# A change to a kernel

A Trainium2 kernel in raw Bass. Each change is traced through the code before it is run; then its result is given, and at the end why.

## The inputs

From the reference program:

~~~python
kernel_name = 'mk_seq_preln_d2_jaxref_r8_2b0eb3'
~~~

The reference program's inputs, by name, type and shape:

~~~text
L0_attn_x: float32 [4, 1024, 128]
L0_attn_ln1_g: float32 [128]
L0_attn_ln1_b: float32 [128]
L0_attn_Wq: float32 [128, 1024]
L0_attn_bq: float32 [1024]
L0_attn_Wk: float32 [128, 1024]
L0_attn_bk: float32 [1024]
L0_attn_Wv: float32 [128, 1024]
L0_attn_bv: float32 [1024]
L0_attn_Wg: float32 [128, 1024]
L0_attn_bg: float32 [1024]
L0_attn_decay_logit: float32 [16]
L0_attn_Wo: float32 [1024, 128]
L0_attn_bo: float32 [128]
L0_attn_ln2_g: float32 [128]
L0_attn_ln2_b: float32 [128]
L0_attn_W1: float32 [128, 512]
L0_attn_b1: float32 [512]
L0_attn_W2: float32 [512, 128]
L0_attn_b2: float32 [128]
L0_ffn_Wg: float32 [128, 16]
L0_ffn_bg: float32 [16]
L0_ffn_bias: float32 [16]
L0_ffn_W1: float32 [16, 128, 256]
L0_ffn_b1: float32 [16, 256]
L0_ffn_W2: float32 [16, 256, 128]
L0_ffn_b2: float32 [16, 128]
L1_attn_Wq: float32 [128, 128]
L1_attn_bq: float32 [128]
L1_attn_Wk: float32 [128, 128]
L1_attn_bk: float32 [128]
L1_attn_Wv: float32 [128, 128]
L1_attn_bv: float32 [128]
L1_attn_Wo: float32 [128, 128]
L1_attn_bo: float32 [128]
L1_ffn_Wq: float32 [128, 128]
L1_ffn_bq: float32 [128]
L1_ffn_Wk: float32 [128, 128]
L1_ffn_bk: float32 [128]
L1_ffn_Wv: float32 [128, 128]
L1_ffn_bv: float32 [128]
L1_ffn_Wo: float32 [128, 128]
L1_ffn_bo: float32 [128]
L1_ffn_Wg: float32 [128, 8]
L1_ffn_bg: float32 [8]
L1_ffn_W1: float32 [8, 128, 512]
L1_ffn_b1: float32 [8, 512]
L1_ffn_W2: float32 [8, 512, 128]
L1_ffn_b2: float32 [8, 128]
L1_ffn_g1: float32 [128]
L1_ffn_be1: float32 [128]
L1_ffn_g2: float32 [128]
L1_ffn_be2: float32 [128]
~~~

## The kernel

This version passes the check below. Parts that the changes do not touch are left out, as marked.

~~~python
import numpy as np
import concourse.bass as bass
from concourse import mybir
from contextlib import ExitStack, contextmanager
F32 = mybir.dt.float32
F32R = mybir.dt.float32r
U32 = mybir.dt.uint32
BF16 = mybir.dt.bfloat16
ALU = mybir.AluOpType
ACT = mybir.ActivationFunctionType
AX = mybir.AxisListType
B, L, D = 4, 1024, 128
P = 128
NT = L // P
HALF = 512
NH = L // HALF
TPH = HALF // P
CH = 16 * 64 // P
FF = 512 // P
# ... lines 20 to 29 left out
PAIRS = 3
ROTS = 3
RESTS = 4
LATE = 2
# ... lines 34 to 36 left out
COLS, at = {}, 0
# ... lines 38 to 43 left out
NCOLS = at
ROWS = {name: i for i, name in enumerate(("bo", "b2", "att0_bv", "att0_bo", "att1_bv", "att1_bo",
                                          "g1", "be1", "g2", "be2"))}
GATES = {name: i for i, name in enumerate(("moe0_bg", "moe0_bias", "moe1_bg"))}
FIRST_LOADS = 12
# ... lines 49 to 51 left out
CONSTS, at = {}, 0
# ... lines 53 to 58 left out
def stage(nc, *names):
    with ExitStack() as ctx:
        sems = [ctx.enter_context(nc.semaphore(n)) for n in names]
# ... lines 62 to 78 left out
def norm_vector(dve, t, sems, src, dst, twice=None, row_gain=None, row_shift=None):
    step, var_ready, std_ready, tile_ready = sems[:4]
    link = chain(dve, step)
    ways = 1 if twice is None else 2
    var, std, rstd, tmp = (t[k][:, 0:ways, :] for k in ("var", "std", "rstd", "tmp"))
    for i in range(NT):
        last = dve.bn_stats(t["stats"][:, i, :], src[:, i, :])
    link(last)
    for i in range(NT):
        last = dve.bn_aggr(t["mv"][:, i, :], t["stats"][:, i, :])
    link(last)
    last = dve.tensor_scalar(t["var"][:, 0, :], t["mv"][:, :, 1], EPS, None, ALU.add)
    if twice is not None:
        last = dve.tensor_scalar(t["var"][:, 1, :], t["mv"][:, :, 1], 1 + EPS, EPS * EPS, ALU.mult, ALU.add)
# ... lines 93 to 99 left out
    for way, to in ((1, twice), (0, dst)):
# ... lines 101 to 107 left out
    if row_gain is not None:
        link(last)
        link(dve.tensor_tensor(dst[:, :, :], dst[:, :, :], row_gain, ALU.mult))
        dve.tensor_tensor(dst[:, :, :], dst[:, :, :], row_shift, ALU.add).then_inc(tile_ready, NT)
# ... lines 112 to 114 left out
def norm_scalar_copy(act, t, sems, dst_t, gain=None, shift=None, bank0=0):
    turned, y_copied = sems[4:6]
    for h in range(NH):
        act.wait_ge(turned, TPH * (h + 1))
        out, bank = dst_t[:, h * HALF:(h + 1) * HALF], t["psum"][:, bank0 + h, :]
        if gain is None:
            act.activation(out, bank, ACT.Copy).then_inc(y_copied, 1)
        else:
            act.activation(out, bank, ACT.Identity, scale=gain, bias=shift).then_inc(y_copied, 1)
def norm_tensor(pe, t, sems, dst, bank0=0):
    for i in range(NT):
        pe.wait_ge(sems[3], i + 1)
        pe.transpose(t["psum"][:, bank0 + i // TPH, (i % TPH) * P:(i % TPH + 1) * P], dst[:, i, :],
                     t["ident"][:, :]).then_inc(sems[4], 1)
# ... lines 129 to 138 left out
def norm_steps(dve, t, link, sems, nth, src, dst):
    var_ready, std_ready, tile_ready = sems
    var, std, rstd, tmp = (t[k][:, 0:1, :] for k in ("var", "std", "rstd", "tmp"))
    for i in range(NT):
        last = dve.bn_stats(t["stats"][:, i, :], src[:, i, :])
    link(last)
    for i in range(NT):
        last = dve.bn_aggr(t["mv"][:, i, :], t["stats"][:, i, :])
    link(last)
    dve.tensor_scalar(t["var"][:, 0, :], t["mv"][:, :, 1], EPS, None, ALU.add).then_inc(var_ready, 1)
    dve.wait_ge(std_ready, nth + 1)
    link(dve.reciprocal(rstd, std))
    link(dve.tensor_tensor(tmp, rstd, rstd, ALU.mult))
    link(dve.tensor_tensor(tmp, tmp, var, ALU.mult))
    link(dve.tensor_scalar(tmp, tmp, -0.5, 1.5, ALU.mult, ALU.add))
    link(dve.tensor_tensor(rstd, rstd, tmp, ALU.mult))
    for i in range(NT):
        dve.tensor_scalar(dst[:, i, :], src[:, i, :], t["mv"][:, i, 0:1], t["rstd"][:, 0, i:i + 1],
# ... lines 157 to 165 stand in the diff
            for i in range(4):
                dve.wait_ge(w_high, i + 1)
                dve.tensor_tensor(w.low[:, i, :], t["ffh"][:, i, :], w.high[:, i, :].bitcast(F32),
                                  ALU.subtract)
            take_low_inputs(dve, t, high)
        @block.scalar
        def _(act):
            norm_scalar_root(act, t, sems, 2)
            act.wait_ge(t["weights_loaded"], 16 * 4)
            for i in range(4):
                act.activation(w.high[:, i, :], t["ffh"][:, i, :], ACT.Copy).then_inc(w_high, 1)
            norm_scalar_copy(act, t, sems, t["y_f"], t["col"]("ln1_g"), t["col"]("ln1_b"))
            split_inputs(act, t, sems, high)
        @block.tensor
        def _(pe):
            norm_tensor(pe, t, sems, t["yn"])
def recurrence(nc, t, w, x, x2):
    units = [(b, c, h) for b in range(B) for c in range(CH) for h in range(NH)]
    NB, LAG, BANKS, T_BANK, OUT = 4, 3, 5, 5, 6
    UB = CH * NH
    psum, col = t["psum"], t["col"]
    with stage(nc, "step", "var_ready", "std_ready", "scales_ready", "tile_ready", "turned", "y_copied", "high", "low", "x_ready",
               "proj_done", "act_used", "dve_used", "scanned", "gated", "out_done", "x_added", "x_summed") as \
            (block, step, var_ready, std_ready, scales_ready, tile_ready, turned, y_copied, high, low, x_ready,
             proj_done, act_used, dve_used, scanned, gated, out_done, x_added, x_summed):
        @block.tensor
        def _(pe):
            def project(u):
# ... lines 194 to 196 left out
                for i, m in enumerate((2, 1, 3, 0)):
                    n = 4 * u + i
                    if n >= BANKS:
                        u0, i0 = divmod(n - BANKS, 4)
                        pe.wait_ge(dve_used if i0 % 2 else act_used, 2 * u0 + i0 // 2 + 1)
                    for k, (a, y) in enumerate(((w.high, "y_high"), (w.high, "y_low"), (w.low, "y_high"))):
                        last = pe.matmul(psum[:, n % BANKS, :], a[:, m, c * P:(c + 1) * P],
                                         t[y][b % 2][:, h * HALF:(h + 1) * HALF], start=(k == 0), stop=(k == 2))
# ... lines 205 to 210 stand in the diff
                for i in range(TPH):
                    last = pe.matmul(psum[:, OUT + h, i * P:(i + 1) * P], t["gated"][:, u % NB, i * P:(i + 1) * P],
# ... lines 213 to 224 stand in the diff
                    project(u)
# ... lines 226 to 231 stand in the diff
        def _(act):
            def root(b):
                act.wait_ge(var_ready, b)
                act.activation(t["std"][:, :, :], t["var"][:, :, :], ACT.Sqrt).then_inc(std_ready, 1)
            def normalise(b, at):
                way = at // NH
                if at == 0:
                    act.wait_ge(scales_ready, b)
                for i in range(at % NH * TPH, (at % NH + 1) * TPH):
                    to, done = (x2[b], x_ready) if way else (t["yn"], tile_ready)
                    act.activation(to[:, i, :], x[b][:, i, :], ACT.Identity, scale=t["rstd"][:, 1 - way, i:i + 1],
                                   bias=t["shift"][:, 1 - way, i:i + 1]).then_inc(done, 1)
            def copy_turned(b, half):
                s = slice(half * HALF, (half + 1) * HALF)
                act.wait_ge(turned, NH * (b - 1) + half + 1)
                if b > 1:
                    act.wait_ge(low, NH * (b - 2) + half + 1)
                act.activation(t["y_f"][:, s], psum[:, T_BANK, :], ACT.Identity, scale=col("ln1_g"), bias=col("ln1_b"))\
                    .then_inc(y_copied, 1)
                act.wait_ge(y_copied, NH * (b - 1) + half + 1)
                if b > 1:
                    act.wait_ge(proj_done, 4 * UB * (b - 1))
                act.activation(t["y_high"][b % 2][:, s], t["y_f"][:, s], ACT.Copy).then_inc(high, 1)
            for u, (b, c, h) in enumerate(units):
                act.wait_ge(proj_done, 4 * u + 1)
                if u >= 2:
                    act.wait_ge(dve_used, 2 * (u - 2) + 1)
                act.activation(t["v"][:, u % 2, :], psum[:, 4 * u % BANKS, :], ACT.Identity,
                               bias=col("bv", c)).then_inc(act_used, 1)
                act.wait_ge(proj_done, 4 * u + 3)
                if u >= 2:
# ... lines 263 to 268 stand in the diff
                    if u % UB in (5, 6, 7, 8):
                        normalise(b + 1, u % UB - 5)
                    if u % UB in (9, 11):
                        copy_turned(b + 1, (u % UB - 9) // 2)
        @block.vector
# ... lines 274 to 282 stand in the diff
                        last = dve.bn_aggr(t["mv"][:, i, :], t["stats"][:, i, :])
                    link(last)
                    dve.tensor_scalar(t["var"][:, 0, :], t["mv"][:, :, 1], EPS, None, ALU.add)
                    dve.tensor_scalar(t["var"][:, 1, :], t["mv"][:, :, 1], 1 + EPS, EPS * EPS, ALU.mult, ALU.add)\
                        .then_inc(var_ready, 1)
                elif at == 4:
                    var, std, rstd, tmp = (t[k][:, :, :] for k in ("var", "std", "rstd", "tmp"))
                    dve.wait_ge(std_ready, b)
                    link(dve.reciprocal(rstd, std))
                    link(dve.tensor_tensor(tmp, rstd, rstd, ALU.mult))
                    link(dve.tensor_tensor(tmp, tmp, var, ALU.mult))
                    link(dve.tensor_scalar(tmp, tmp, -0.5, 1.5, ALU.mult, ALU.add))
                    link(dve.tensor_tensor(rstd, rstd, tmp, ALU.mult))
# ... lines 296 to 298 left out
                    link(dve.scalar_tensor_tensor(t["shift"][:, 0, :], means, -1.0, t["rstd"][:, 0, :], ALU.mult, ALU.mult))
                    dve.scalar_tensor_tensor(t["shift"][:, 1, :], means, -1.0, t["rstd"][:, 1, :], ALU.mult, ALU.mult)\
                        .then_inc(scales_ready, 1)
            def sum_up(b):
                dve.wait_ge(x_added, b + 1)
                for h in range(NH):
                    dve.wait_ge(out_done, UB * (b + 1) - NH + h + 1)
                    s = slice(h * TPH, (h + 1) * TPH)
                    dve.scalar_tensor_tensor(x2[b][:, s, :], psum[:, OUT + h, :].rearrange("p (a d) -> p a d", d=D),
                                             64 ** -0.5, x2[b][:, s, :], ALU.mult, ALU.add).then_inc(x_summed, 1)
            for u, (b, c, h) in enumerate(units):
                dve.wait_ge(proj_done, 4 * u + 2)
                dve.wait_ge(act_used, 2 * u + 1)
                dve.scalar_tensor_tensor(t["kv"][:, u % 2, :], psum[:, (4 * u + 1) % BANKS, :], col("bk", c),
# ... lines 313 to 318 left out
                start = t["state"][:, (u - 1) % 2, HALF - 1:HALF] if h else 0.0
                dve.tensor_tensor_scan(t["state"][:, u % 2, :], t["decay"][:, c:c + 1].to_broadcast([P, HALF]),
                                       t["kv"][:, u % 2, :], start, ALU.mult, ALU.add).then_inc(scanned, 1)
                dve.wait_ge(proj_done, 4 * u + 4)
                dve.wait_ge(act_used, 2 * u + 2)
                dve.scalar_tensor_tensor(t["qg"][:, u % 2, :], psum[:, (4 * u + 3) % BANKS, :], col("bq", c),
# ... lines 325 to 335 stand in the diff
                    half = (u % UB - 12) // 2
                    s = slice(half * HALF, (half + 1) * HALF)
                    pool.wait_ge(high, NH * b + half + 1)
                    pool.tensor_tensor(t["y_low"][(b + 1) % 2][:, s], t["y_f"][:, s],
                                       t["y_high"][(b + 1) % 2][:, s].bitcast(F32), ALU.subtract).then_inc(low, 1)
                pool.wait_ge(scanned, u + 1)
                pool.wait_ge(dve_used, 2 * u + 2)
                if u >= NB:
                    pool.wait_ge(out_done, u - NB + 1)
                pool.tensor_tensor(t["gated"][:, u % NB, :], t["state"][:, u % 2, :], t["qg"][:, u % 2, :],
                                   ALU.mult).then_inc(gated, 1)
                if b + 1 < B and u % UB == 10:
                    pool.wait_ge(x_ready, NT * (b + 1))
                    pool.tensor_tensor(x2[b + 1], x2[b + 1], t["row"]("bo"), ALU.add).then_inc(x_added, 1)
def feed_forward(nc, t, w, x, x2):
    psum, col = t["psum"], t["col"]
    NF, T_BANK, OUT = FF * NH, 4, 6
    with stage(nc, "step", "var_ready", "std_ready", "tile_ready", "turned", "y_copied", "hidden", "gelued", "out_done",
               "b2_added", "x_added", "x_summed") as \
            (block, step, var_ready, std_ready, tile_ready, turned, y_copied, hidden, gelued, out_done,
             b2_added, x_added, x_summed):
        @block.tensor
# ... lines 358 to 366 stand in the diff
                for n in range(NF):
# ... lines 368 to 374 stand in the diff
                pe.wait_ge(gelued, NF * (b + 1))
                for i in range(NT):
                    if b and i % TPH == 0:
                        pe.wait_ge(x_summed, NH * (b - 1) + i // TPH + 1)
                    for f in range(FF):
                        last = pe.matmul(psum[:, OUT + i // TPH, (i % TPH) * P:(i % TPH + 1) * P],
# ... lines 381 to 387 stand in the diff
                    turn(b + 1)
                down(b)
# ... lines 390 to 406 stand in the diff
                for n in range(NF):
                    f, h = n // NH, n % NH
                    act.wait_ge(hidden, NF * b + n + 1)
                    if b and f == 0:
                        act.wait_ge(out_done, NT * (b - 1) + TPH * (h + 1))
                    act.activation(t["ffh"][:, f, h * HALF:(h + 1) * HALF], psum[:, n % 4, :], ACT.Gelu,
                                   bias=col("b1", f)).then_inc(gelued, 1)
                if b + 1 < B:
                    copy_turned(b + 1)
        @block.gpsimd
        def _(pool):
            for b in range(B):
                pool.tensor_tensor(x[b], x[b], t["row"]("b2"), ALU.add).then_inc(b2_added, 1)
                pool.wait_ge(b2_added, b + 1)
                pool.tensor_tensor(x[b], x[b], x2[b], ALU.add).then_inc(x_added, 1)
        @block.vector
# ... lines 423 to 432 stand in the diff
                dve.wait_ge(x_added, b + 1)
                for h in range(NH):
                    dve.wait_ge(out_done, NT * b + TPH * (h + 1))
                    s = slice(h * TPH, (h + 1) * TPH)
                    dve.tensor_tensor(x[b][:, s, :], psum[:, OUT + h, :].rearrange("p (a d) -> p a d", d=D),
                                      x[b][:, s, :], ALU.add).then_inc(x_summed, 1)
def pick_two(dve, link, t, layer, E, to_exp, exped):
    lg, mx, ix, sel, wt, tmp = (t[k] for k in ("lg", "mx8", "ix8", "sel", "wt", "tmp2"))
    L3 = [P, B * NT, E]
    if layer:
        link(dve.tensor_reduce(tmp[:, :, 0], lg[:, :, :], AX.X, ALU.max))
        dve.tensor_tensor(lg[:, :, :], lg[:, :, :], tmp[:, :, 0:1].to_broadcast(L3), ALU.subtract).then_inc(to_exp, 1)
# ... lines 445 to 449 left out
        last = dve.max(mx[:, i, :], lg[:, i, :])
    link(last)
    for i in range(B * NT):
        last = dve.max_index(ix[:, i, :], mx[:, i, :], lg[:, i, :])
# ... lines 454 to 459 left out
    else:
        dve.tensor_tensor(tmp[:, :, 0], mx[:, :, 1], mx[:, :, 0], ALU.subtract).then_inc(to_exp, 1)
# ... lines 462 to 466 left out
    psum, T, TE = t["psum"], B * NT, B * NT * E
# ... lines 468 to 474 left out
        def _(act):
            act.wait_ge(to_exp, 1)
            if layer:
                act.activation(lg[:, :, :], lg[:, :, :], ACT.Exp).then_inc(exped, 1)
            else:
                act.activation(t["tmp2"][:, :, 1], t["tmp2"][:, :, 0], ACT.Exp).then_inc(exped, 1)
        @block.tensor
        def _(pe):
            pe.wait_ge(both_ready, 1)
            both_flat = both[:, :, :].rearrange("p t e -> p (t e)")
            pe.matmul(psum[:, 0, 0:TE], t["before"][:, :], both_flat, start=True, stop=True)
            pe.matmul(psum[:, 1, 0:TE], t["ones"][:, :], both_flat, start=True, stop=True).then_inc(counted, 1)
# ... lines 487 to 524 left out
    psum, T = t["psum"], B * NT
# ... lines 526 to 549 left out
        def _(pe):
            for n in range(pairs):
                if n % G == 0:
                    pe.wait_ge(lo_ready, n // G + 1)
                pe.wait_ge(hi_ready, n + 1)
                last = pe.matmul(psum[:, 2, 0:tiles], t["lo_hot"][:, (n // G) % 2, n % G, :],
                                 t["hi_hot"][:, n % (2 * G), 0:tiles], start=(n == 0), stop=(n == pairs - 1))
                last.then_inc(used, 1)
def expert_tiles(nc, t, layer, tiles, F, func):
    psum, W1, W2, B1 = t["psum"], 0, F * P, 2 * F * P
    B2 = B1 + F
    NX, NST = PLACES, 3
    with stage(nc, "staged", "turned", "x_ready", "hidden", "activated", "y_done", "y_ready",
# ... lines 563 to 568 left out
        def _(pool):
            pool.wait_ge(t["n_stored"], 16 * B * (layer + 1))
            for i in range(tiles):
                if i >= NX:
                    pool.wait_ge(turned, i - NX + 1)
                pool.indirect_dma_start(t["x_in"][:, i % NX, :], None, t["n_rows"],
                                        bass.IndirectOffsetOnAxis(ap=t["token_of"][:, i:i + 1], axis=0))\
                    .then_inc(gathered[i % NX], 16)
        @block.sync
        def _(sp):
            for i in range(tiles):
                sp.wait_ge(y_ready, i + 1)
                sp.dma_start(t["answers"][i * P:(i + 1) * P, :], t["y_out"][:, i % NX, :]).then_inc(stored[i % NX], 16)
            for i in range(tiles - NX, tiles):
                sp.wait_ge(stored[i % NX], 16 * (i // NX + 1))
        @block.tensor
        def _(pe):
            def turn(i):
                pe.wait_ge(gathered[i % NX], gathers[i % NX] + 16 * (i // NX + 1))
                if i >= 2:
                    pe.wait_ge(x_ready, i - 1)
                pe.transpose(psum[:, i % 2, 0:P], t["x_in"][:, i % NX, :], t["ident"][:, :]).then_inc(turned, 1)
# ... lines 591 to 617 left out
        def _(act):
            for i in range(tiles):
                act.wait_ge(hidden, i + 1)
                if i >= 2:
                    act.wait_ge(y_done, i - 1)
                for f in range(F):
                    act.activation(t["hid"][:, i % 2, f, :], psum[:, 2 + i % 2, f * P:(f + 1) * P], func,
                                   bias=t["stage"][:, i % NST, B1 + f:B1 + f + 1]).then_inc(activated, 1)
# ... lines 626 to 673 left out
def gate_logits(nc, t, w, layer, E, x, n):
    psum, src = t["psum"], (x, n)[layer]
    with stage(nc, "step", "var_ready", "std_ready", "tile_ready", "scaled", "shifted", "turned", "y_copied", "done",
               "added") as (block, step, var_ready, std_ready, tile_ready, scaled, shifted, turned, y_copied, done, added):
        @block.sync
        def _(sp):
            for b in range(B):
                if layer:
                    sp.wait_ge(shifted, b + 1)
                else:
                    sp.wait_ge(tile_ready, NT * (b + 1))
                sp.dma_start(t["n_rows"][b * L:(b + 1) * L, :].rearrange("(i p) d -> p i d", p=P), n[b])\
                    .then_inc(t["n_stored"], 16)
        if layer:
            @block.gpsimd
            def _(pool):
                for b in range(B):
                    pool.wait_ge(tile_ready, NT * (b + 1))
                    pool.tensor_tensor(n[b], n[b], t["row"]("g1"), ALU.mult).then_inc(scaled, 1)
                    pool.wait_ge(scaled, b + 1)
                    pool.tensor_tensor(n[b], n[b], t["row"]("be1"), ALU.add).then_inc(shifted, 1)
        @block.scalar
        def _(act):
            def root(b):
                act.wait_ge(var_ready, b + 1)
                act.activation(t["std"][:, b % 2, :], t["var"][:, b % 2, :], ACT.Sqrt).then_inc(std_ready, 1)
            root(0)
            for b in range(B):
                if b + 1 < B:
                    root(b + 1)
                for h in range(NH):
                    act.wait_ge(turned, NT * b + TPH * (h + 1))
                    if b:
                        act.wait_ge(done, NH * (b - 1) + h + 1)
                    act.activation(t["y_t"][:, h * HALF:(h + 1) * HALF], psum[:, 2 * (b % 2) + h, :], ACT.Copy)\
                        .then_inc(y_copied, 1)
        @block.tensor
        def _(pe):
            def turn(b):
                for i in range(NT):
                    if b >= 2 and i % TPH == 0:
                        pe.wait_ge(y_copied, NH * (b - 2) + i // TPH + 1)
                    if not layer:
                        pe.wait_ge(tile_ready, NT * b + i + 1)
                    elif i == 0:
                        pe.wait_ge(shifted, b + 1)
                    pe.transpose(psum[:, 2 * (b % 2) + i // TPH, (i % TPH) * P:(i % TPH + 1) * P], n[b][:, i, :],
                                 t["ident"][:, :]).then_inc(turned, 1)
# ... lines 722 to 736 left out
        def _(dve):
            link = chain(dve, step)
            stats, mv, rstd, tmp = (t[k] for k in ("stats", "mv_all", "rstd", "tmp"))
# ... lines 740 to 774 left out
def finish(nc, t, x, n):
    xn, x2 = t["xn"], t["x2"]
    with stage(nc, "mixed", "step", "var_ready", "std_ready", "normed", "added") as \
            (block, mixed, step, var_ready, std_ready, normed, added):
        @block.sync
        def _(sp):
            for b in range(B):
                for h in range(NH):
                    sp.wait_ge(added, NH * b + h + 1)
                    sp.dma_start(t["out_v"][b, :, h * TPH:(h + 1) * TPH, :], x[b](h * TPH, TPH))\
                        .then_inc(t["out_stored"], 16)
            sp.wait_ge(t["out_stored"], 16 * NH * B)
        @block.gpsimd
        def _(pool):
            for b in range(B):
                if b >= 2:
                    pool.wait_ge(mixed, 2 * NT * (b - 1))
                fetch(pool, t, b)
        @block.scalar
        def _(act):
            for b in range(B):
                act.wait_ge(var_ready, b + 1)
                act.activation(t["std"][:, 0:1, :], t["var"][:, 0:1, :], ACT.Sqrt).then_inc(std_ready, 1)
        @block.vector
        def _(dve):
            link = chain(dve, step)
            for b in range(B):
                wait_for_fetch(dve, t, 1, b)
                combine(dve, t, b, mixed, lambda i, n: xn[:, i:i + n, :], n[b], 2 * NT * b)
                norm_steps(dve, t, link, (var_ready, std_ready, normed), b, xn, x2)
                dve.wait_ge(normed, NT * (b + 1))
                link(dve.tensor_tensor(x2[:, :, :], x2[:, :, :], t["row"]("g2"), ALU.mult))
                link(dve.tensor_tensor(x2[:, :, :], x2[:, :, :], t["row"]("be2"), ALU.add))
                for h in range(NH):
                    dve.tensor_tensor(x[b](h * TPH, TPH), x[b](h * TPH, TPH), x2[:, h * TPH:(h + 1) * TPH, :],
                                      ALU.add).then_inc(added, 1)
def wait_for_pair(eng, t, layer, pair):
    uses = len(range(pair % PAIRS, 2 * B, PAIRS))
    eng.wait_ge(t["pair_stored"][pair % PAIRS], 16 * len(TERMS) * (layer * uses + pair // PAIRS + 1))
# ... lines 814 to 822 left out
def wait_for_group(eng, t, layer, g):
    eng.wait_ge(t["group_loaded"][g % NKF], 16 * 2 * GH * (GROUPS // NKF * layer + g // NKF + 1))
def attention_inputs(nc, t, w, layer, a):
    psum, col = t["psum"], t["col"]
    wq, wk, wqr, wkr, wv, wo = w.att[layer]
    jobs = [(b, k, h) for b in range(B) for k in range(2) for h in range(NH)]
    JB = 2 * NH
    T_BANK, V_BANK = 6, 4
    def after(b):
        return layer == 0 and b == 1
# ... lines 833 to 841 stand in the diff
                if term[k] == piece:
                    eng.dma_start(t["parts"][b, k, :, i * DH:(i + 1) * DH, :], a["pieces"][piece][:, pair % PAIRS, :])\
                        .then_inc(t["pair_stored"][pair % PAIRS], 16)
        @block.sync
        def _(sp):
            sp.dma_start(t["cos"][:, :], a["cos_in"]).then_inc(loaded, 16)
            sp.dma_start(t["sin"][:, :], a["sin_in"]).then_inc(loaded, 16)
            if layer == 0:
                sp.wait_ge(row_set, 2)
                for b in range(B):
                    for k in range(2):
                        sp.dma_start(t["parts"][b, k, :, len(TERMS) * DH:, :],
                                     a["pieces"][k][0:HEADS, 0:1, :].to_broadcast([HEADS, FIXED, L]))\
                            .then_inc(rows_stored, 16)
# ... lines 856 to 862 stand in the diff
                        sp.wait_ge(cleared, 2)
                    load_group(sp, t, layer, a, 0)
        @block.tensor
        def _(pe):
            def turn(b):
                for i in range(NT):
                    if b and i % TPH == 0:
                        pe.wait_ge(y_copied, NH * (b - 1) + i // TPH + 1)
                    pe.wait_ge(tile_ready, NT * b + i + 1)
                    pe.transpose(psum[:, T_BANK + i // TPH, (i % TPH) * P:(i % TPH + 1) * P], a["norm"][b](i, 1)
                                 .rearrange("p a d -> p (a d)"), t["ident"][:, :]).then_inc(turned, 1)
            def project(b, ks):
                y = a["y"][b % 2]
                for n in range(JB * b, JB * (b + 1)):
                    _, k, h = jobs[n]
                    if k not in ks:
                        continue
                    if n >= 2:
                        pe.wait_ge(rot_used, n - 1)
                    pe.wait_ge(y_copied, NH * b + h + 1)
                    for i, m in enumerate(((wq, wqr), (wk, wkr))[k]):
                        pe.matmul(psum[:, 2 * (n % 2) + i, :], m, y[:, h * HALF:(h + 1) * HALF],
                                  start=True, stop=True).then_inc(proj_done, 1)
            def values(b):
                y = a["y"][b % 2]
                for i in range(NT):
                    h = i // TPH
                    if b and i % TPH == 0:
                        pe.wait_ge(v_used, NH * (b - 1) + h + 1)
                    last = pe.matmul(psum[:, V_BANK + h, (i % TPH) * P:(i % TPH + 1) * P], y[:, i * P:(i + 1) * P],
                                     wv, start=True, stop=True)
                    if i % TPH == TPH - 1:
                        last.then_inc(v_done, 1)
            turn(0)
            for b in range(B):
                project(b, (0,))
                if b + 1 < B and not after(b + 1):
                    turn(b + 1)
                project(b, (1,))
                values(b)
                if after(b + 1):
                    turn(b + 1)
        def take_rest(eng, n):
            b, k, h = jobs[n]
# ... lines 907 to 913 stand in the diff
            b, k, h = jobs[n]
# ... lines 915 to 921 stand in the diff
            def norm(b):
                if layer == 0:
                    wait_for_fetch(dve, t, 0, b)
                    combine(dve, t, b, mixed, a["x"][b], a["x"][b], 2 * NT * b)
                var, std, rstd, tmp = (t[k][:, 0, :] for k in ("var", "std", "rstd", "tmp"))
                for i in range(NT):
                    last = dve.bn_stats(t["stats"][:, i, :], a["x"][b](i, 1).rearrange("p a d -> p (a d)"))
                link(last)
                for i in range(NT):
                    last = dve.bn_aggr(t["mv"][:, i, :], t["stats"][:, i, :])
                link(last)
                dve.tensor_scalar(var, t["mv"][:, :, 1], EPS, None, ALU.add).then_inc(var_ready, 1)
                dve.wait_ge(std_ready, b + 1)
                link(dve.reciprocal(rstd, std))
                link(dve.tensor_tensor(tmp, rstd, rstd, ALU.mult))
# ... lines 937 to 939 left out
                dve.scalar_tensor_tensor(t["shift"][:, 0, :], t["mv"][:, :, 0], -1.0, rstd, ALU.mult, ALU.mult)\
                    .then_inc(scales_ready, 1)
            def rotate(b):
                for n in range(JB * b, JB * (b + 1)):
                    _, k, h = jobs[n]
                    s = slice(h * HALF, (h + 1) * HALF)
                    name = "qk"[k]
                    dve.wait_ge(proj_done, 2 * n + 1)
                    if n >= 2:
                        dve.wait_ge(summed, n - 1)
                    dve.scalar_tensor_tensor(a["ra"][:, n % 2, :], psum[:, 2 * (n % 2), :], col(f"att{layer}_b{name}"),
                                             t["cos"][:, s], ALU.add, ALU.mult).then_inc(rot_a, 1)
                    dve.wait_ge(proj_done, 2 * n + 2)
                    dve.scalar_tensor_tensor(a["rb"][:, n % 2, :], psum[:, 2 * (n % 2) + 1, :],
                                             col(f"att{layer}_b{name}r"), t["sin"][:, s],
                                             ALU.add, ALU.mult).then_inc(rot_used, 1)
                    dve.wait_ge(rot_a, n + 1)
                    dve.wait_ge(rot_used, n + 1)
                    if n >= ROTS:
                        dve.wait_ge(rest, n - ROTS + 1)
                    dve.tensor_tensor(a["rot"][:, n % ROTS, :], a["ra"][:, n % 2, :], a["rb"][:, n % 2, :],
# ... lines 961 to 967 stand in the diff
                    dve.wait_ge(v_done, NH * b + h + 1)
                    dve.tensor_tensor(t["v_ext"][:, b * NT + h * TPH:b * NT + (h + 1) * TPH, 0:HEADS * VE]
                                      .rearrange("p i (h c) -> p i h c", c=VE)[:, :, :, 0:DH],
                                      psum[:, V_BANK + h, :].rearrange("p (i h d) -> p i h d", i=TPH, d=DH),
                                      bias.rearrange("p i (h d) -> p i h d", d=DH), ALU.add).then_inc(v_used, 1)
                if rested_by_vector(b):
                    take_rest(dve, JB * (b + 1) - 1)
            if layer == 0:
                dve.memset(a["pieces"][0][0:HEADS, 0, :], 0.0).then_inc(row_set, 1)
                dve.memset(a["pieces"][1][0:HEADS, 0, :], -1.0).then_inc(row_set, 1)
                dve.memset(t["v_ext"][:, :, :], 1.0)
                dve.memset(a["qs"][:, :, :, :], 0.0).then_inc(cleared, 1)
                dve.memset(a["ks"][:, :, :, :], 0.0).then_inc(cleared, 1)
            norm(0)
            dve.wait_ge(loaded, 32)
            if layer == 0:
                dve.wait_ge(rows_stored, 16 * 2 * B)
            for b in range(B):
                if b + 1 < B and not after(b + 1):
                    norm(b + 1)
# ... lines 988 to 996 stand in the diff
                for b in range(B):
                    if b >= 2:
                        pool.wait_ge(mixed, 2 * NT * (b - 1))
                    fetch(pool, t, b)
# ... lines 1001 to 1011 stand in the diff
                act.wait_ge(var_ready, b + 1)
                act.activation(t["std"][:, 0:1, :], t["var"][:, 0:1, :], ACT.Sqrt).then_inc(std_ready, 1)
                act.wait_ge(scales_ready, b + 1)
                for i in range(NT):
                    act.activation(a["norm"][b](i, 1).rearrange("p a d -> p (a d)"),
                                   a["x"][b](i, 1).rearrange("p a d -> p (a d)"), ACT.Identity,
                                   scale=t["rstd"][:, 0, i:i + 1], bias=t["shift"][:, 0, i:i + 1]).then_inc(tile_ready, 1)
                if b >= 2:
                    act.wait_ge(v_done, NH * (b - 1))
                for h in range(NH):
                    act.wait_ge(turned, NT * b + TPH * (h + 1))
                    act.activation(a["y"][b % 2][:, h * HALF:(h + 1) * HALF], psum[:, T_BANK + h, :], ACT.Copy)\
                        .then_inc(y_copied, 1)
            def first_piece(n):
                b, k, h = jobs[n]
                c, pair = slice(h * HALF, (h + 1) * HALF), 2 * b + k
                act.wait_ge(summed, n + 1)
                if pair >= PAIRS:
                    wait_for_pair(act, t, layer, pair - PAIRS)
                act.activation(a["pieces"][0][:, pair % PAIRS, c], a["rot"][:, n % ROTS, :], ACT.Copy).then_inc(piece0, 1)
                if h == NH - 1:
                    act.wait_ge(piece0, n + 1)
                    store(act, b, k, 0)
            def second_piece(n):
                b, k, h = jobs[n]
                c, pair = slice(h * HALF, (h + 1) * HALF), 2 * b + k
                act.wait_ge(rest, n + 1)
                act.activation(a["pieces"][1][:, pair % PAIRS, c], a["rest"][:, n % RESTS, :], ACT.Copy).then_inc(piece1, 1)
                if h == NH - 1:
                    act.wait_ge(piece1, n + 1)
# ... lines 1042 to 1084 left out
    psum = t["psum"]
# ... lines 1086 to 1323 left out
def build(nc, x_in, cols_in, rows_in, gates_in, ident_in, cos_in, sin_in, w0_in, wo_in, w1_in, w2_in,
          att_in, gate_in, consts_in, moe0_in, moe1_in, out):
    with ExitStack() as ctx:
        names = {}
        def sb(name, shape, dt=F32, where=ctx):
            names[name] = names.get(name, 0) + 1
            return where.enter_context(nc.sbuf_tensor(f"{name}_{names[name]}", shape, dt))
        t = {}
        t["psum"] = ctx.enter_context(nc.psum_tensor("psum", [P, 8, HALF], F32))
# ... lines 1333 to 1336 left out
        cols, rows, gates = sb("cols", [P, NCOLS]), sb("rows", [P, len(ROWS), D]), sb("gates", [P, len(GATES), 16])
        t["rows"] = rows
        t["ident"] = sb("ident", [P, P])
# ... lines 1340 to 1342 left out
        t["first_loaded"] = ctx.enter_context(nc.semaphore("first_loaded"))
        t["decay"] = sb("decay", [P, CH])
        t["stats"], t["mv"] = sb("stats", [P, NT, 6]), sb("mv", [P, NT, 2])
# ... lines 1346 to 1372 left out
            def _(sp):
                for to, of in ((x_all[:, 0:NT, :], x_v[:, 0:NT, :]), (cols[:, :], cols_in), (t["ident"][:, :], ident_in)):
                    sp.dma_start(to, of).then_inc(loaded, 16)
                sp.wait_ge(loaded, 48)
            @block.scalar
            def _(act):
                act.wait_ge(loaded, 48)
                lo, hi = COLS["decay"]
                act.activation(t["decay"][:, :], cols[:, lo:hi], ACT.Sigmoid)
# ... lines 1382 to 1388 left out
        with ExitStack() as scope:
# ... lines 1390 to 1395 left out
            t["yn"], t["y_f"] = sb("yn", [P, NT, D], where=scope), sb("y_f", [P, L], where=scope)
# ... lines 1397 to 1408 left out
            x, x2 = ([tiles[:, b * NT:(b + 1) * NT, :] for b in range(B)] for tiles in (x_all, n_all))
# ... lines 1410 to 1462 left out
                    a["pieces"] = [sb(f"piece{i}_", [P, PAIRS, L], BF16, where=inner) for i in range(PIECES)]
                    a["rest"] = sb("rest", [P, RESTS, HALF], where=inner)
# ... lines 1465 to 1483 left out
def layout(i):
# ... lines 1485 to 1503 left out
    rows = {"bo": "L0_attn_bo", "b2": "L0_attn_b2", "att0_bv": "L1_attn_bv", "att0_bo": "L1_attn_bo",
# ... lines 1505 to 1550 left out
~~~

## The check

Each version is built for the chip and then run in the instruction-level simulator with its race detector on. The run must end, and the outputs must be finite and agree with the reference within bounds. A version can fail by a data race, a semaphore race, a deadlock, NaN or inf, wrong values, a read of memory that it has not written, or a refusal by the build. The simulator fills memory that was never written with NaN and refuses most reads of bytes that still belong to an earlier tile.

## Change 1, to the kernel above

~~~diff
--- before.py
+++ after.py
@@ -157,9 +157,6 @@
                           ALU.subtract, ALU.mult).then_inc(tile_ready, 1)
 def recurrence_start(nc, t, w):
     with stage(nc, *NORM, "high", "w_high") as (block, *sems, high, w_high):
-        @block.sync
-        def _(sp):
-            sp.wait_ge(t["first_loaded"], 16 * (FIRST_LOADS - 4))
         @block.vector
         def _(dve):
             norm_vector(dve, t, sems, t["x"](), t["xn"], twice=t["yn"])
@@ -205,6 +202,8 @@
                     last.then_inc(proj_done, 1)
             def output(u):
                 b, c, h = units[u]
+                if u == 0:
+                    pe.wait_ge(t["first_loaded"], 16 * (FIRST_LOADS - 4))
                 pe.wait_ge(gated, u + 1)
                 if b and c == 0:
                     pe.wait_ge(x_summed, NH * (b - 1) + h + 1)
@@ -213,12 +212,12 @@
                                      w.o[:, c, :], start=(c == 0 and i == 0), stop=(c == CH - 1),
                                      skip_group_check=True)
                 last.then_inc(out_done, 1)
-            def turn(b, half):
+            def turn(b, half, rows=t["yn"]):
                 if NH * (b - 1) + half:
                     pe.wait_ge(y_copied, NH * (b - 1) + half)
                 pe.wait_ge(tile_ready, NT * (b - 1) + TPH * (half + 1))
                 for i in range(TPH):
-                    last = pe.transpose(psum[:, T_BANK, i * P:(i + 1) * P], t["yn"][:, half * TPH + i, :], t["ident"][:, :])
+                    last = pe.transpose(psum[:, T_BANK, i * P:(i + 1) * P], rows[:, half * TPH + i, :], t["ident"][:, :])
                 last.then_inc(turned, 1)
             for u in range(len(units) + LAG):
                 if u < len(units):
@@ -226,6 +225,8 @@
                     b, at = divmod(u, UB)
                     if b + 1 < B and at in (8, 10):
                         turn(b + 1, (at - 8) // 2)
+                    if b + 1 == B and at in (8, 10):
+                        turn(B, (at - 8) // 2, t["xn"])
                 if u >= LAG:
                     output(u - LAG)
         @block.scalar
@@ -263,6 +264,19 @@
                     act.wait_ge(dve_used, 2 * (u - 2) + 2)
                 act.activation(t["g"][:, u % 2, :], psum[:, (4 * u + 2) % BANKS, :], ACT.Sigmoid,
                                bias=col("bg", c)).then_inc(act_used, 1)
+                if b + 1 == B:
+                    if u % UB == 3:
+                        root(B)
+                    if u % UB in (5, 6):
+                        act.wait_ge(scales_ready, B)
+                        for i in range((u % UB - 5) * TPH, (u % UB - 4) * TPH):
+                            act.activation(t["xn"][:, i, :], x2[0][:, i, :], ACT.Identity, scale=t["rstd"][:, 0, i:i + 1],
+                                           bias=t["shift"][:, 0, i:i + 1]).then_inc(tile_ready, 1)
+                    if u % UB in (9, 11):
+                        half = (u % UB - 9) // 2
+                        act.wait_ge(turned, NH * (B - 1) + half + 1)
+                        act.activation(t["y_ff"][0][:, half * HALF:(half + 1) * HALF], psum[:, T_BANK, :], ACT.Identity,
+                                       scale=col("ln2_g"), bias=col("ln2_b")).then_inc(y_copied, 1)
                 if b + 1 < B:
                     if u % UB == 3:
                         root(b + 1)
@@ -274,9 +288,12 @@
         def _(dve):
             link = chain(dve, step)
             def prepare(b, at):
+                src = x[b] if b < B else x2[0]
                 if at == 1:
+                    if b == 1:
+                        dve.wait_ge(t["first_loaded"], 16 * (FIRST_LOADS - 4))
                     for i in range(NT):
-                        last = dve.bn_stats(t["stats"][:, i, :], x[b][:, i, :])
+                        last = dve.bn_stats(t["stats"][:, i, :], src[:, i, :])
                     link(last)
                 elif at == 2:
                     for i in range(NT):
@@ -325,11 +342,11 @@
                                          t["g"][:, u % 2, :], ALU.add, ALU.mult).then_inc(dve_used, 1)
                 if b and u % UB == 2:
                     sum_up(b - 1)
-                if b + 1 < B:
-                    prepare(b + 1, u % UB)
+                prepare(b + 1, u % UB)
             sum_up(B - 1)
         @block.gpsimd
         def _(pool):
+            pool.wait_ge(t["first_loaded"], 16 * (FIRST_LOADS - 4))
             pool.tensor_tensor(x2[0][:, :, :], t["xn"][:, :, :], t["row"]("bo"), ALU.add).then_inc(x_added, 1)
             for u, (b, c, h) in enumerate(units):
                 if b + 1 < B and u % UB in (12, 14):
@@ -358,9 +375,9 @@
         def _(pe):
             def turn(b):
                 for i in range(NT):
-                    if b and i % TPH == 0:
-                        pe.wait_ge(y_copied, NH * (b - 1) + i // TPH + 1)
-                    pe.wait_ge(tile_ready, NT * b + i + 1)
+                    if b >= 2 and i % TPH == 0:
+                        pe.wait_ge(y_copied, NH * (b - 2) + i // TPH + 1)
+                    pe.wait_ge(tile_ready, NT * (b - 1) + i + 1)
                     pe.transpose(psum[:, T_BANK + i // TPH, (i % TPH) * P:(i % TPH + 1) * P], t["xn"][:, i, :],
                                  t["ident"][:, :]).then_inc(turned, 1)
             def up(b):
@@ -368,7 +385,8 @@
                     f, h = n // NH, n % NH
                     if NF * b + n >= 4:
                         pe.wait_ge(gelued, NF * b + n - 3)
-                    pe.wait_ge(y_copied, NH * b + h + 1)
+                    if b:
+                        pe.wait_ge(y_copied, NH * (b - 1) + h + 1)
                     pe.matmul(psum[:, n % 4, :], w.w1[:, f * P:(f + 1) * P], t["y_ff"][b % 2][:, h * HALF:(h + 1) * HALF],
                               start=True, stop=True).then_inc(hidden, 1)
             def down(b):
@@ -381,7 +399,6 @@
                                          t["ffh"][:, f, i * P:(i + 1) * P], w.w2[:, f, :],
                                          start=(f == 0), stop=(f == FF - 1))
                     last.then_inc(out_done, 1)
-            turn(0)
             for b in range(B):
                 up(b)
                 if b + 1 < B:
@@ -390,17 +407,15 @@
         @block.scalar
         def _(act):
             def root(b):
-                act.wait_ge(var_ready, b + 1)
+                act.wait_ge(var_ready, b)
                 act.activation(t["std"][:, 0:1, :], t["var"][:, 0:1, :], ACT.Sqrt).then_inc(std_ready, 1)
             def copy_turned(b):
                 if b >= 2:
                     act.wait_ge(hidden, NF * (b - 1))
                 for h in range(NH):
-                    act.wait_ge(turned, NT * b + TPH * (h + 1))
+                    act.wait_ge(turned, NT * (b - 1) + TPH * (h + 1))
                     act.activation(t["y_ff"][b % 2][:, h * HALF:(h + 1) * HALF], psum[:, T_BANK + h, :], ACT.Identity,
                                    scale=col("ln2_g"), bias=col("ln2_b")).then_inc(y_copied, 1)
-            root(0)
-            copy_turned(0)
             for b in range(B):
                 if b + 1 < B:
                     root(b + 1)
@@ -423,10 +438,9 @@
         def _(dve):
             link = chain(dve, step)
             def norm(b):
-                if b:
-                    dve.wait_ge(turned, NT * b)
-                norm_steps(dve, t, link, (var_ready, std_ready, tile_ready), b, x2[b], t["xn"])
-            norm(0)
+                if b >= 2:
+                    dve.wait_ge(turned, NT * (b - 1))
+                norm_steps(dve, t, link, (var_ready, std_ready, tile_ready), b - 1, x2[b], t["xn"])
             for b in range(B):
                 if b + 1 < B:
                     norm(b + 1)
@@ -833,9 +847,15 @@
     def rested_by_vector(b):
         return layer == 0 and b < 2
     with stage(nc, "loaded", "row_set", "rows_stored", "mixed", "step", "var_ready", "std_ready", "scales_ready", "tile_ready", "turned",
-               "y_copied", "proj_done", "rot_a", "rot_used", "summed", "piece0", "rest", "piece1", "piece2", "v_done", "v_used", "cleared") as \
+               "y_copied", "proj_done", "rot_a", "rot_used", "summed", "piece0", "rest", "piece1", "piece2", "piece2_v", "v_done", "v_used", "cleared") as \
             (block, loaded, row_set, rows_stored, mixed, step, var_ready, std_ready, scales_ready, tile_ready, turned,
-             y_copied, proj_done, rot_a, rot_used, summed, piece0, rest, piece1, piece2, v_done, v_used, cleared):
+             y_copied, proj_done, rot_a, rot_used, summed, piece0, rest, piece1, piece2, piece2_v, v_done, v_used, cleared):
+        first_by_vector = len(jobs) // 2 if layer else 0
+        def wait_for_last(eng, n):
+            if n >= first_by_vector:
+                eng.wait_ge(piece2_v, n - first_by_vector + 1)
+            else:
+                eng.wait_ge(piece2, n + 1)
         def store(eng, b, k, piece):
             pair = 2 * b + k
             for i, term in enumerate(TERMS):
@@ -856,7 +876,7 @@
             for b in range(B):
                 for k in range(2):
                     pair = 2 * b + k
-                    sp.wait_ge(piece2, NH * (pair + 1))
+                    wait_for_last(sp, NH * (pair + 1) - 1)
                     store(sp, b, k, 2)
                 if b == 1:
                     if layer == 0:
@@ -907,7 +927,7 @@
             c, pair = slice(h * HALF, (h + 1) * HALF), 2 * b + k
             eng.wait_ge(piece0, n + 1)
             if n >= RESTS:
-                eng.wait_ge(piece2, n - RESTS + 1)
+                wait_for_last(eng, n - RESTS)
             eng.tensor_tensor(a["rest"][:, n % RESTS, :], a["rot"][:, n % ROTS, :],
                               a["pieces"][0][:, pair % PAIRS, c], ALU.subtract).then_inc(rest, 1)
         def last_piece(eng, n):
@@ -915,7 +935,8 @@
             c, pair = slice(h * HALF, (h + 1) * HALF), 2 * b + k
             eng.wait_ge(piece1, n + 1)
             eng.tensor_tensor(a["pieces"][2][:, pair % PAIRS, c], a["rest"][:, n % RESTS, :],
-                              a["pieces"][1][:, pair % PAIRS, c], ALU.subtract).then_inc(piece2, 1)
+                              a["pieces"][1][:, pair % PAIRS, c], ALU.subtract)\
+                .then_inc(piece2_v if n >= first_by_vector else piece2, 1)
         @block.vector
         def _(dve):
             link = chain(dve, step)
@@ -961,7 +982,7 @@
                                       ALU.add).then_inc(summed, 1)
                     if rested_by_vector(b) and n > JB * b:
                         take_rest(dve, n - 1)
-                    if layer == 0 and n >= LATE:
+                    if n >= LATE and n - LATE >= first_by_vector:
                         last_piece(dve, n - LATE)
                 bias = t["rows"][:, ROWS[f"att{layer}_bv"]:ROWS[f"att{layer}_bv"] + 1, :].to_broadcast([P, TPH, D])
                 for h in range(NH):
@@ -988,9 +1009,8 @@
                 rotate(b)
                 if after(b + 1):
                     norm(b + 1)
-            if layer == 0:
-                for n in range(len(jobs) - LATE, len(jobs)):
-                    last_piece(dve, n)
+            for n in range(len(jobs) - LATE, len(jobs)):
+                last_piece(dve, n)
         @block.gpsimd
         def _(pool):
             if layer == 0:
@@ -1001,11 +1021,8 @@
             for n in range(len(jobs)):
                 if not rested_by_vector(n // JB):
                     take_rest(pool, n)
-                if layer and n >= LATE:
+                if n >= LATE and n - LATE < first_by_vector:
                     last_piece(pool, n - LATE)
-            if layer:
-                for n in range(len(jobs) - LATE, len(jobs)):
-                    last_piece(pool, n)
         @block.scalar
         def _(act):
             def copy_turned(b):
~~~

### Trace

1. The hunks, in the diff's order:
   - recurrence_start: the SP wait on `first_loaded` goes.
   - PE `output(0)`: gains that wait.
   - PE `turn`: gains `rows`, and is called for b = B on `xn` (T_BANK 5).
   - ACT in the last batch: a root, a normalise of `x2[0]` into `xn`, and a copy into `y_ff[0]`.
   - DVE `prepare`: runs for b = 4 with src `x2[0]`, and waits on `first_loaded` at b = 1.
   - Pool: the same wait first.
   - feed_forward: all batch-0 norm, turn and copy work is removed, and counts drop by one batch.
   - attention_inputs: new semaphore `piece2_v`, with `last_piece` split between Pool and DVE.

2. Constants: CH = 8, NH = 2, UB = 16, TPH = 4, NT = 8, B = 4, NF = 8. There are 64 recurrence units, and the last batch is u = 48..63.

3. Removed wait. Which engine reads loaded data in `recurrence` before a wait?
   - Pool's first instruction reads `row("bo")`, after its new wait.
   - PE reads `w.o` only in `output`, whose u = 0 call waits.
   - DVE reads x[1] at u = 1 in `prepare(1, 1)`, after its wait. Batches 2 and 3 come later on the same engine.
   - ACT reads x[b] in `normalise`, after `act.wait_ge(scales_ready, b)`, which DVE raises after its wait.
   - `cols`, `ident` and x[0] had their own `loaded` wait of 48, and `ffh` is covered by `weights_loaded`.

   feed_forward's `w1`/`w2` (PE) and `row("b2")` (Pool) belong to engines that have waited by then. Every printed reader is covered.

4. Could the partial value 16 * (12 - 4) = 128 be met by the wrong loads? The increments are in left-out lines. The four projection weight loads have their own `weights_loaded`, awaited at 16 * 4, so 128 agrees with eight loads left on `first_loaded`. This cannot be confirmed from the printed lines, and no printed line adds to that semaphore afterwards.

5. `prepare(4, at)` on DVE.
   - At u = 49, bn_stats reads `x2[0]`. Its last writer is `sum_up(0)` at u = 18, on DVE itself, and many `link` waits lie between (the first in `prepare(2, 2)` at u = 18). So the same-engine read-after-write, which the Trainium skill's Vector page says needs a semaphore, has one.
   - At u = 50, `var_ready` becomes 4. ACT's `root(4)` waits 4 at its unit 51 and raises `std_ready` to 4. DVE waits 4 at u = 52 and raises `scales_ready` to 4. ACT waits 4 at units 53 and 54.

   DVE's unit 52 needs only ACT's first 52 units plus unit 52's own `act_used`, which ACT reaches after root at 51. No cycle.

6. Do the new writes to `shift`, `rstd` and `std` overtake readers of batch 3? ACT's `normalise(3, ..)` ran in units 37..40. DVE passes `act_used` of unit 50 before these writes, and ACT's queue is strict FIFO. `root(4)` follows `var_ready` 4, issued long after the linked reciprocal of batch 3 read `std`. Closed.

7. Which scale is right for LN2? `var[:, 0]` is var + EPS, the plain variance, and `normalise` uses index 1 - way, so index 0 makes the plain norm that goes into x2. The new activation uses `rstd[:, 0]` and `shift[:, 0]` = -mean * rstd, the same value as norm_steps' (x - mean) * rstd. Gain and shift are `ln2_g`/`ln2_b`, as in feed_forward.

8. Overwriting `xn`: Pool reads it for `x2[0] = xn + bo`, then raises `x_added` to 1. DVE waits that in `sum_up(0)` and later raises `scales_ready`, for which ACT waits. The chain orders read before write. The later reader is `turn(4, half)`.

9. Turn counts. `tile_ready` is 8 for each of batches 1..3 = 24, then 28 and 32 from the new ACT loop. `turn(4, 0)` waits 24 + 4 = 28 and `turn(4, 1)` waits 32. For `y_copied`, batches 1..3 give 6; `turn(4, 0)` waits 6 and `turn(4, 1)` waits 7. ACT at unit 57 waits `turned` 7, copies and makes `y_copied` 7; at unit 59 it waits 8. PE issues turns at units 56 and 58. PE at 56 needs ACT's unit 54 at most for `tile_ready`; at 58 it needs ACT's unit 57. Projections for those units are already issued. No cycle, and bank 5 is disjoint from 0..4 and 6..7.

10. `y_ff[0]` is written by ACT in the recurrence. Its allocation is in left-out lines, and nothing in the diff moves it. The last copy, at unit 59, ends inside the stage, and feed_forward opens after it; the passing code relies on the same stage boundary for x2. So `up(0)` without a `y_copied` wait reads finished data.

11. feed_forward counts.
   - b = 1: DVE norm has nth 0, `var_ready` 1, root waits 1, `std_ready` 1 is awaited as nth + 1 = 1. `tile_ready` runs 1..8; `turn(1)` waits 8 * 0 + i + 1; `copy_turned(1)` waits `turned` 4 and 8; `up(1)` waits `y_copied` 1 and 2.
   - b = 2: DVE waits `turned` 8 before rewriting `xn`; PE waits `y_copied` 1, 2 before banks 4, 5; ACT waits `hidden` 8 before rewriting `y_ff[0]`, which is `up(0)` done.
   - b = 3: `turned` 16, `y_copied` 3, 4, `hidden` 16.

   All match. `turn(1)` comes between `up(0)` and `down(0)`, and DVE's `norm(1)` is first on its queue, so nothing stalls.

12. attention_inputs, layer 0: `first_by_vector` = 0, so every last piece is DVE's on `piece2_v`, with SP and `take_rest` waiting `piece2_v` n + 1. That is the old schedule under a new name.

13. Layer 1: 16 jobs, `first_by_vector` = 8.
   - Pool at n = 2..9 does pieces 0..7; DVE at n = 10..15 does 8..13, then 14 and 15 at the tail. Each piece is made once.
   - Semaphores: `piece2` comes only from Pool and ends at 8; `piece2_v` only from DVE, and also ends at 8. SP waits 2, 4, 6, 8 on `piece2`, then 2, 4, 6, 8 on `piece2_v`. One producer each, so no mixed increments.
   - Pool `take_rest(11)` waits `piece2` 8, made at n = 9. `take_rest(12)` waits `piece2_v` 1, made by DVE at n = 10 from job 8's rest and piece1, which Pool and ACT supply earlier. At n = 15 it waits 4: job 11, done at DVE's n = 13.

14. Could DVE block the rest? `last_piece(dve, 8)` waits `piece1` 9, after ACT's second piece of job 8, which needs Pool's `rest` 9 and `piece0` 9. DVE has already raised `summed` 11, so nothing it owes is pending. ACT's issue order is left out; layer 0 uses the same lag of 2 with Pool resting jobs 8..15.

15. Data order: DVE reads `rest` after `piece1`, which ACT raised after waiting `rest`. Overwriting `pieces[2]` slots follows `wait_for_pair` in ACT's first piece, then `piece0`, `rest`, `piece1`. Closed. All operands are in SBUF.

16. Weighing: no fault was found. The riskiest new access is ACT writing `xn` and `y_ff[0]` inside the recurrence, closed by `act.wait_ge(scales_ready, B)` and the `turned` count of 7 and 8. The residual risk is the unseen `first_loaded` increments. The forecast is a pass.

Verdict before the run: it passes the check (chance of passing: 83 in 100).

### Result

The version passed the check. It also gave the right result on a Trainium2 chip.

## Why change 1 passed

A near version failed with a semaphore race:

~~~text
SemaphoreRace: DVE (I-20248) increments semaphore 254:piece2 from 8 to 9 and is not ordered after SP (I-19827)'s wait for it >= 8, which can be met by Pool (I-20354) (incremented it to 7), Pool (I-20359) (incremented it to 8) and also by Pool (I-20354) (incremented it to 7) and this update: on hardware the wait may pass after either.
~~~

From that version to this one (the hunks that bear on the fault; 2 others are left out):

~~~diff
--- before.py
+++ after.py
@@ -845,12 +845,16 @@
     def after(b):
         return layer == 0 and b == 1
-    def last_by_vector(n):
-        return layer == 0 or n >= len(jobs) // 2
     def rested_by_vector(b):
         return layer == 0 and b < 2
     with stage(nc, "loaded", "row_set", "rows_stored", "mixed", "step", "var_ready", "std_ready", "scales_ready", "tile_ready", "turned",
-               "y_copied", "proj_done", "rot_a", "rot_used", "summed", "piece0", "rest", "piece1", "piece2", "v_done", "v_used", "cleared") as \
+               "y_copied", "proj_done", "rot_a", "rot_used", "summed", "piece0", "rest", "piece1", "piece2", "piece2_v", "v_done", "v_used", "cleared") as \
             (block, loaded, row_set, rows_stored, mixed, step, var_ready, std_ready, scales_ready, tile_ready, turned,
-             y_copied, proj_done, rot_a, rot_used, summed, piece0, rest, piece1, piece2, v_done, v_used, cleared):
+             y_copied, proj_done, rot_a, rot_used, summed, piece0, rest, piece1, piece2, piece2_v, v_done, v_used, cleared):
+        first_by_vector = len(jobs) // 2 if layer else 0
+        def wait_for_last(eng, n):
+            if n >= first_by_vector:
+                eng.wait_ge(piece2_v, n - first_by_vector + 1)
+            else:
+                eng.wait_ge(piece2, n + 1)
         def store(eng, b, k, piece):
             pair = 2 * b + k
@@ -873,5 +877,5 @@
                 for k in range(2):
                     pair = 2 * b + k
-                    sp.wait_ge(piece2, NH * (pair + 1))
+                    wait_for_last(sp, NH * (pair + 1) - 1)
                     store(sp, b, k, 2)
                 if b == 1:
@@ -924,5 +928,5 @@
             eng.wait_ge(piece0, n + 1)
             if n >= RESTS:
-                eng.wait_ge(piece2, n - RESTS + 1)
+                wait_for_last(eng, n - RESTS)
             eng.tensor_tensor(a["rest"][:, n % RESTS, :], a["rot"][:, n % ROTS, :],
                               a["pieces"][0][:, pair % PAIRS, c], ALU.subtract).then_inc(rest, 1)
@@ -932,5 +936,6 @@
             eng.wait_ge(piece1, n + 1)
             eng.tensor_tensor(a["pieces"][2][:, pair % PAIRS, c], a["rest"][:, n % RESTS, :],
-                              a["pieces"][1][:, pair % PAIRS, c], ALU.subtract).then_inc(piece2, 1)
+                              a["pieces"][1][:, pair % PAIRS, c], ALU.subtract)\
+                .then_inc(piece2_v if n >= first_by_vector else piece2, 1)
         @block.vector
         def _(dve):
~~~

The place most easily broken is the hand-over of the last pieces in layer 1 of `attention_inputs`. Pool makes jobs 0 to 7 and DVE makes jobs 8 to 15, on queues that do not order each other.

The near version split the jobs at the same half, but every piece incremented `piece2`. SP's `sp.wait_ge(piece2, NH * (pair + 1))` for pair 3 waits for 8 and is meant to follow jobs 6 and 7. Before job 8's last piece, DVE waits for `piece1` 9. That needs Pool's `take_rest` of job 8, which Pool issues before it makes pieces 6 and 7. The DVE increment is therefore unordered with those two. The message says so: the wait for >= 8 can be met by Pool's increments to 7 and 8, or by the one to 7 and DVE's update. A store of pair 3 could then likely precede job 7's piece (not run). The deciding rule is the message's: "on hardware the wait may pass after either".

Here `.then_inc(piece2_v if n >= first_by_vector else piece2, 1)` gives each semaphore one producer, and `wait_for_last` picks the matching one. SP waits for `piece2` at 2, 4, 6, 8 and then for `piece2_v` at 2, 4, 6, 8. `take_rest` uses the same helper.

The trace in hindsight. The forecast was right. Step 13 decided it: "One producer each, so no mixed increments" is the property that the near version lacked. Its counts recount correctly: Pool makes pieces 0 to 7 at n = 2 to 9, DVE makes 8 to 13 at n = 10 to 15 and then 14 and 15, and `take_rest(12)` waits for `piece2_v` 1.

Step 16 named the writes of `xn` and `y_ff[0]` as riskiest, while the near run broke at the place step 13 had closed. Step 4 (the `first_loaded` increments), step 10 (the allocation of `y_ff`) and step 14 (ACT's issue order) rested on left-out lines. The pass settles those doubts for the simulator, and the separate chip run gave right results.

To carry over. When a change splits the producers of one counted semaphore between two engines, check whether the second engine's first increment is ordered after the waits meant for the first engine's last ones, or after the increments that those waits count; if neither, order it so, or give each engine its own semaphore and let every waiter choose by job.
